# Filler matmuls on the tensor engine through the second scan and routing block, with a bf16 operand tile, a semaphore and a spare PSUM bank

A Trainium2 kernel in raw Bass, reviewed for correctness before it was run.

## The reference

~~~python
import numpy as np
import jax
import jax.numpy as jnp
def _softmax(x, axis=-1):
    return jax.nn.softmax(x, axis=axis)
def _gelu(x):
    return jax.nn.gelu(x, approximate=True)
def _silu(x):
    return jax.nn.silu(x)
def _sigmoid(x):
    return jax.nn.sigmoid(x)
def _layernorm(x, axis=-1, eps=1e-05):
    m = jnp.mean(x, axis=axis, keepdims=True)
    v = jnp.var(x, axis=axis, keepdims=True)
    return (x - m) / jnp.sqrt(v + eps)
def _scatter_add(tgt, idx, src, axis=0):
    return tgt.at[idx].add(src)
def _segment_sum(src, seg, n):
    return jax.ops.segment_sum(src, seg, n)
kernel_name = 'mk_adaln_attn_ffn_d1_seqx_r8_cedd83'
def setup_inputs(seed: int=0):
    np.random.seed(seed)
    _w = jnp.asarray
    def _rec_inputs():
        import jax
        import jax.numpy as jnp
        _rk = jax.random.key(seed)
        x = -1.528e-05 + 0.9999 * jax.random.normal(jax.random.fold_in(_rk, 1), (32, 128, 128), jnp.float32)
        _lenS = 128 - jax.random.randint(jax.random.fold_in(_rk, 7), (32,), 0, max(1, 128 // 4) + 1, jnp.int32)
        _lenS2 = 128 - jax.random.randint(jax.random.fold_in(_rk, 8), (32,), 0, max(1, 128 // 4) + 1, jnp.int32)
        cond_1024 = -0.00608245 + 1.00131 * jax.random.normal(jax.random.fold_in(_rk, 11), (32, 128), jnp.float32)
        return (x, cond_1024)
    x, cond_1024 = _rec_inputs()
    def _L0_cond_setup():
        import jax, jax.numpy as jnp
        import numpy as np
        LATENT = 128
        key = jax.random.key(seed)
        k1, k2, k3, k4 = jax.random.split(key, 4)
        B, T, D = (64, 64, LATENT)
        h_t = jax.random.normal(k1, (B, D), dtype=jnp.float32)
        z = jax.random.normal(k2, (B, T, D), dtype=jnp.float32)
        bound = 1.0 / np.sqrt(2 * D)
        W = jax.random.uniform(k3, (D, 2 * D), minval=-bound, maxval=bound, dtype=jnp.float32)
        b = jax.random.uniform(k4, (D,), minval=-bound, maxval=bound, dtype=jnp.float32)
        alpha = jnp.full((D,), 0.1, dtype=jnp.float32)
        return {'h_t': h_t, 'z': z, 'W': W, 'b': b, 'alpha': alpha}
    _L0_cond_all = _L0_cond_setup()
    _L0_cond_in = {k: v for k, v in _L0_cond_all.items() if k in ('W', 'b', 'alpha')}
    del _L0_cond_all
    def _L0_attn_setup():
        import jax, jax.numpy as jnp
        import numpy as np
        NUM_HEADS = 16
        MAX_REL = 128
        def _rel_embeds(table, q_len, k_len):
            dist = jnp.arange(q_len)[:, None] - jnp.arange(k_len)[None, :]
            idx = jnp.clip(dist, -MAX_REL, MAX_REL) + MAX_REL
            return table[idx]
        key = jax.random.key(seed)
        ks = jax.random.split(key, 11)
        B, T, E = (4, 128, 128)
        D = E // NUM_HEADS
        P = 2 * MAX_REL + 1
        s = 0.02
        return {'hidden_states': jax.random.normal(ks[0], (B, T, E), jnp.float32), 'Wq': jax.random.normal(ks[1], (E, E), jnp.float32) * s, 'bq': jax.random.normal(ks[2], (E,), jnp.float32) * s, 'Wk': jax.random.normal(ks[3], (E, E), jnp.float32) * s, 'bk': jax.random.normal(ks[4], (E,), jnp.float32) * s, 'Wv': jax.random.normal(ks[5], (E, E), jnp.float32) * s, 'bv': jax.random.normal(ks[6], (E,), jnp.float32) * s, 'Wo': jax.random.normal(ks[7], (E, E), jnp.float32) * s, 'bo': jax.random.normal(ks[8], (E,), jnp.float32) * s, 'rel_k_emb': jax.random.normal(ks[9], (P, D), jnp.float32) * s, 'rel_v_emb': jax.random.normal(ks[10], (P, D), jnp.float32) * s}
    _L0_attn_all = _L0_attn_setup()
    _L0_attn_in = {k: v for k, v in _L0_attn_all.items() if k in ('Wq', 'bq', 'Wk', 'bk', 'Wv', 'bv', 'Wo', 'bo', 'rel_k_emb', 'rel_v_emb')}
    del _L0_attn_all
    def _L0_cond2_setup():
        import jax, jax.numpy as jnp
        import numpy as np
        N, T, D, H = (128, 64, 128, 128)
        key = jax.random.key(seed)
        k1, k2, k3, k4 = jax.random.split(key, 4)
        x = jax.random.normal(k1, (N, T, D), dtype=jnp.float32)
        h0 = jax.random.normal(k2, (N, H), dtype=jnp.float32)
        Wx = jax.random.normal(k3, (D, H), dtype=jnp.float32) / np.sqrt(D)
        Wh = jax.random.normal(k4, (H, H), dtype=jnp.float32) / np.sqrt(H)
        b = jnp.zeros((H,), dtype=jnp.float32)
        return {'x': x, 'h0': h0, 'Wx': Wx, 'Wh': Wh, 'b': b}
    _L0_cond2_all = _L0_cond2_setup()
    _L0_cond2_in = {k: v for k, v in _L0_cond2_all.items() if k in ('Wx', 'Wh', 'b')}
    del _L0_cond2_all
    def _L0_ffn_setup():
        import jax, jax.numpy as jnp
        import numpy as np
        TOP_K = 2
        key = jax.random.key(seed)
        ks = jax.random.split(key, 5)
        B, N, C, FF, E = (2, 256, 128, 512, 8)
        x = jax.random.normal(ks[0], (B, N, C), dtype=jnp.float32)
        router_w = jax.random.normal(ks[1], (E, C), dtype=jnp.float32) * 0.02
        lim1 = np.sqrt(6.0 / (FF + C))
        expert_w1 = jax.random.uniform(ks[2], (E, FF, C), dtype=jnp.float32, minval=-lim1, maxval=lim1)
        expert_b1 = jnp.zeros((E, FF), dtype=jnp.float32)
        expert_w2 = jax.random.uniform(ks[3], (E, C, FF), dtype=jnp.float32, minval=-lim1, maxval=lim1)
        expert_b2 = jnp.zeros((E, C), dtype=jnp.float32)
        return {'x': x, 'router_w': router_w, 'expert_w1': expert_w1, 'expert_b1': expert_b1, 'expert_w2': expert_w2, 'expert_b2': expert_b2}
    _L0_ffn_all = _L0_ffn_setup()
    _L0_ffn_in = {k: v for k, v in _L0_ffn_all.items() if k in ('router_w', 'expert_w1', 'expert_b1', 'expert_w2', 'expert_b2')}
    del _L0_ffn_all
    return {'x': x, 'cond_1024': cond_1024, 'L0_cond_W': _L0_cond_in['W'], 'L0_cond_b': _L0_cond_in['b'], 'L0_cond_alpha': _L0_cond_in['alpha'], 'L0_attn_Wq': _L0_attn_in['Wq'], 'L0_attn_bq': _L0_attn_in['bq'], 'L0_attn_Wk': _L0_attn_in['Wk'], 'L0_attn_bk': _L0_attn_in['bk'], 'L0_attn_Wv': _L0_attn_in['Wv'], 'L0_attn_bv': _L0_attn_in['bv'], 'L0_attn_Wo': _L0_attn_in['Wo'], 'L0_attn_bo': _L0_attn_in['bo'], 'L0_attn_rel_k_emb': _L0_attn_in['rel_k_emb'], 'L0_attn_rel_v_emb': _L0_attn_in['rel_v_emb'], 'L0_cond2_Wx': _L0_cond2_in['Wx'], 'L0_cond2_Wh': _L0_cond2_in['Wh'], 'L0_cond2_b': _L0_cond2_in['b'], 'L0_ffn_router_w': _L0_ffn_in['router_w'], 'L0_ffn_expert_w1': _L0_ffn_in['expert_w1'], 'L0_ffn_expert_b1': _L0_ffn_in['expert_b1'], 'L0_ffn_expert_w2': _L0_ffn_in['expert_w2'], 'L0_ffn_expert_b2': _L0_ffn_in['expert_b2']}
def reference(x, cond_1024, L0_cond_W, L0_cond_b, L0_cond_alpha, L0_attn_Wq, L0_attn_bq, L0_attn_Wk, L0_attn_bk, L0_attn_Wv, L0_attn_bv, L0_attn_Wo, L0_attn_bo, L0_attn_rel_k_emb, L0_attn_rel_v_emb, L0_cond2_Wx, L0_cond2_Wh, L0_cond2_b, L0_ffn_router_w, L0_ffn_expert_w1, L0_ffn_expert_b1, L0_ffn_expert_w2, L0_ffn_expert_b2):
    import jax
    import jax.numpy as jnp
    def _L0_cond_ref(h_t, z, W, b, alpha):
        import jax, jax.numpy as jnp
        import numpy as np
        LATENT = 128
        D = h_t.shape[-1]
        Wh = W[:, :D]
        Wz = W[:, D:]
        leak = 1.0 - alpha
        def step(h, z_t):
            gate = jax.nn.sigmoid(h @ Wh.T + z_t @ Wz.T + b)
            h_new = jnp.tanh(h * leak + gate * z_t)
            return (h_new, h_new)
        _, hs = jax.lax.scan(step, h_t, jnp.swapaxes(z, 0, 1))
        return jnp.swapaxes(hs, 0, 1)
    def _L0_attn_ref(hidden_states, Wq, bq, Wk, bk, Wv, bv, Wo, bo, rel_k_emb, rel_v_emb):
        import jax, jax.numpy as jnp
        import numpy as np
        NUM_HEADS = 16
        MAX_REL = 128
        def _rel_embeds(table, q_len, k_len):
            dist = jnp.arange(q_len)[:, None] - jnp.arange(k_len)[None, :]
            idx = jnp.clip(dist, -MAX_REL, MAX_REL) + MAX_REL
            return table[idx]
        B, T, E = hidden_states.shape
        H = NUM_HEADS
        D = E // H
        scaling = jnp.sqrt(jnp.asarray(D, hidden_states.dtype))
        q = hidden_states @ Wq.T + bq
        k = hidden_states @ Wk.T + bk
        v = hidden_states @ Wv.T + bv
        qh = q.reshape(B, T, H, D).transpose(0, 2, 1, 3)
        kh = k.reshape(B, T, H, D).transpose(0, 2, 1, 3)
        vh = v.reshape(B, T, H, D).transpose(0, 2, 1, 3)
        score1 = jnp.einsum('bhqd,bhkd->bhqk', qh, kh)
        rel_k = _rel_embeds(rel_k_emb, T, T)
        s2 = jnp.einsum('bhqd,qkd->qbhk', qh, rel_k)
        s2 = s2.reshape(T, H, B, T).transpose(2, 1, 0, 3)
        scores = (score1 + s2) / scaling
        attn = jax.nn.softmax(scores, axis=-1)
        w1 = jnp.einsum('bhqk,bhkd->bhqd', attn, vh)
        rel_v = _rel_embeds(rel_v_emb, T, T)
        se = attn.reshape(B * H, T, T).transpose(1, 0, 2)
        w2 = jnp.einsum('qnk,qkd->qnd', se, rel_v)
        w2 = w2.reshape(T, H, B, D).transpose(2, 1, 0, 3)
        out = (w1 + w2).transpose(0, 2, 1, 3).reshape(B, T, E)
        return out @ Wo.T + bo
    def _L0_cond2_ref(x, h0, Wx, Wh, b):
        import jax, jax.numpy as jnp
        import numpy as np
        N, T, D, H = (128, 64, 128, 128)
        xp = jnp.einsum('ntd,dh->nth', x, Wx) + b
        def step(prev_h, xp_t):
            next_h = jnp.tanh(xp_t + prev_h @ Wh)
            return (next_h, next_h)
        _, h = jax.lax.scan(step, h0, jnp.swapaxes(xp, 0, 1))
        return jnp.swapaxes(h, 0, 1)
    def _L0_ffn_ref(x, router_w, expert_w1, expert_b1, expert_w2, expert_b2):
        import jax, jax.numpy as jnp
        import numpy as np
        TOP_K = 2
        router_logits = jnp.einsum('bnc,ec->bne', x, router_w)
        router_probs = jax.nn.softmax(router_logits, axis=-1)
        expert_weights, expert_idx = jax.lax.top_k(router_probs, TOP_K)
        expert_weights = expert_weights / (expert_weights.sum(axis=-1, keepdims=True) + 1e-09)
        h = jnp.einsum('bnc,efc->bnef', x, expert_w1) + expert_b1
        h = jax.nn.gelu(h, approximate=False)
        out_all = jnp.einsum('bnef,ecf->bnec', h, expert_w2) + expert_b2
        out_k = jnp.take_along_axis(out_all, expert_idx[..., None], axis=2)
        return (out_k * expert_weights[..., None]).sum(axis=2)
    x = x + _L0_attn_ref(_L0_cond_ref(cond_1024, x, L0_cond_W, L0_cond_b, L0_cond_alpha), L0_attn_Wq, L0_attn_bq, L0_attn_Wk, L0_attn_bk, L0_attn_Wv, L0_attn_bv, L0_attn_Wo, L0_attn_bo, L0_attn_rel_k_emb, L0_attn_rel_v_emb)
    x = x + _L0_ffn_ref(_L0_cond2_ref(x, cond_1024, L0_cond2_Wx, L0_cond2_Wh, L0_cond2_b), L0_ffn_router_w, L0_ffn_expert_w1, L0_ffn_expert_b1, L0_ffn_expert_w2, L0_ffn_expert_b2)
    return x
_drawn_inputs = setup_inputs
def setup_inputs(seed=0):
    import zlib
    import numpy as np
    out = dict(_drawn_inputs(seed))
    spreads = {'L0_cond_alpha': (0.10000000149011612, 0.6),
     'L0_cond2_b': (0.0, 0.1),
     'L0_ffn_expert_b1': (0.0, 0.1),
     'L0_ffn_expert_b2': (0.0, 0.1)}
    factors = {'L0_cond_W': 5.983,
     'L0_cond_b': 22.788,
     'L0_attn_Wq': 8.0,
     'L0_attn_bq': 21.374,
     'L0_attn_Wk': 8.0,
     'L0_attn_bk': 64.0,
     'L0_attn_Wv': 3.492,
     'L0_attn_bv': 3.392,
     'L0_attn_Wo': 2.963,
     'L0_attn_rel_k_emb': 24.8,
     'L0_attn_rel_v_emb': 8.0}
    for name, (base, spread) in spreads.items():
        noise = np.random.default_rng([zlib.crc32(name.encode()), seed]).standard_normal(out[name].shape)
        drawn = base * np.exp(spread * noise) if base else spread * noise
        out[name] = jnp.asarray(drawn.astype(out[name].dtype))
    for name, factor in factors.items():
        out[name] = (out[name] * factor).astype(out[name].dtype)
    return out
~~~

## The kernel before

This version passed the check below.

Parts that the change does not touch are left out, as marked.

~~~python
from contextlib import ExitStack
import concourse.bass as bass
from concourse import mybir
F32 = mybir.dt.float32
U32 = mybir.dt.uint32
I32 = mybir.dt.int32
ALU = mybir.AluOpType
ACT = mybir.ActivationFunctionType
AX = mybir.AxisListType
P = 128
B = 32
T = 128
D = 128
H = 16
DH = D // H
QUAD = 4
NHG = H // QUAD
BANK = 512
E = 8
FF = 512
FC = FF // P
TC = BANK // B
NCH = T // TC
JT = BANK // P
GB = 4
NG = B // GB
N = B * T
NT = N // P
CAP = N + P
NS = 72
NULL = NS - 2 * N // P
MT = NT + 1
REL = 2 * T - 1
def build(nc, a):
    with ExitStack() as ctx:
        def sb(name, shape, dt=F32):
            return ctx.enter_context(nc.sbuf_tensor(name, shape, dt))
        def sem(name):
            return ctx.enter_context(nc.semaphore(name))
        s2_dram = nc.dram_tensor("s2_scratch", (H * B, T, T), F32).ap()
        ident = sb("ident", [P, P])
        q_all = sb("q_all", [P, B, T])
        wz, wh = sb("wz", [P, D]), sb("wh", [P, D])
        wq, wk, wv, wo = (sb(n, [P, D]) for n in ("wq", "wk", "wv", "wo"))
        wx2, wh2 = sb("wx2", [P, D]), sb("wh2", [P, D])
        cols = sb("cols", [P, 6])
        bv_bc = sb("bv_bc", [P, D])
        leak = sb("leak", [P, 1])
        hs = sb("hs", [P, T, B])
        xT = q_all[:].rearrange("p b t -> p (b t)").rearrange("p (t b) -> p t b", b=B)
        TOT = hs[:].rearrange("p t b -> p (t b)").rearrange("p (b h d) -> p b h d", h=H, d=DH)
        att = ctx.enter_context(ExitStack())
        def sba(name, shape, dt=F32):
            return att.enter_context(nc.sbuf_tensor(name, shape, dt))
        k_all = sba("k_all", [P, B, T])
        KB = [sba(f"KB{i}", [P, QUAD, QUAD, T]) for i in range(2)]
        V9 = sba("V9", [P, B, H, DH + 1])
        relv = sba("relv", [P, T, DH])
        scan = ctx.enter_context(ExitStack())
        def sbs(name, shape, dt=F32):
            return scan.enter_context(nc.sbuf_tensor(name, shape, dt))
        xT1 = sbs("xT1", [P, T, B])
        h0 = sbs("h0", [P, B])
        xz = [sbs(f"xz{i}", [P, TC, B, 2]) for i in range(2)]
        gl = sbs("gl", [P, B, 2])
        pre = sbs("pre", [P, B, 2])
        mask = sbs("mask", [P, QUAD])
        RK = sbs("RK", [P, REL])
        QD = [sbs(f"QD{i}", [P, QUAD, QUAD, B]) for i in range(3)]
        SETS = 4
        stage = [sbs(f"s2stage{i}", [P, NHG, QUAD, T]) for i in range(SETS)]
        banks = ctx.enter_context(nc.psum_tensor("banks", [P, 8 * BANK], F32))
        ps = [banks[:, i * BANK:(i + 1) * BANK] for i in range(8)]
        s_scan_in = sem("scan_inputs_loaded")
        s_x = [sem(f"inputs_loaded{i}") for i in range(2)]
        s_xz = [sem(f"paired_inputs_loaded{i}") for i in range(2)]
        s_att_in = sem("projection_inputs_loaded")
        s_late = sem("attention_weights_loaded")
        s_leak = sem("leak_ready")
        s_gpre = sem("gate_sums_ready")
        s_gate = sem("gate_ready")
        s_pre = sem("tanh_input_ready")
        s_h = sem("state_ready")
        s_qps = sem("query_sums_ready")
        s_kps = sem("key_sums_ready")
        s_qd = sem("query_blocks_ready")
        s_qf = sem("queries_copied")
        s_kf = sem("keys_copied")
        s_s2 = sem("relative_scores_ready")
        s_s2c = sem("relative_scores_copied")
        s_s2w = [sem(f"relative_scores_written{i}") for i in range(SETS)]
        s_vps = sem("value_sums_ready")
        s_vf = sem("values_copied")
        s2_out = s2_dram.rearrange("(g n) q k -> n g q k", g=NHG)
        VG = B // 4
        NQ = T // QUAD
        def state(t):
            return hs[:, t, :] if t >= 0 else h0[:]
        def relk_window(j, t):
            return RK[32 * j:32 * j + 32, T - 1 - t:2 * T - 1 - t]
        def quad(G):
            return slice(QUAD * G, QUAD * G + QUAD)
        with nc.Block() as block:
            @block.sync
            def _(sp):
                for dst, src in ((wz[:], a["wz"]), (wh[:], a["wh"]), (h0[:], a["condT"]), (cols[:], a["cols"])):
                    sp.dma_start(dst, src).then_inc(s_scan_in, 16)
                sp.dma_start(xT1[:, 0:TC, :], a["xT"][:, 0:TC, :]).then_inc(s_x[0], 16)
                sp.dma_start(xz[0][:], a["xz"][:, 0:TC]).then_inc(s_xz[0], 16)
                sp.dma_start(RK[:], a["rk"]).then_inc(s_att_in, 16)
# ... lines 111 to 131 left out
            def _(pe):
                pe.wait_ge(s_scan_in, 16 * 4)
                def project(w, bank, G):
                    return pe.matmul(ps[bank][:, 0:QUAD * B], w[:], hs[:, quad(G), :], start=True, stop=True)
                def input_sums(G):
                    if G == 0 or G == QUAD:
                        pe.wait_ge(s_x[G // QUAD], 16)
                    pe.matmul(ps[G % 2][:, 0:QUAD * B], wz[:], xT1[:, quad(G), :], start=True, stop=False,
                              skip_group_check=True)
                def query_sums(G):
                    if G == 0:
# ... lines 143 to 150 left out
                def scores(t):
# ... lines 152 to 156 left out
                    for j in range(QUAD):
                        mm = pe.matmul(ps[4 + j][:, tl * T:(tl + 1) * T],
                                       QD[G % 3][32 * j:32 * j + 32, tl].rearrange("p h b -> p (h b)"),
                                       relk_window(j, t), start=True, stop=True, tile_position=(32 * j, 0))
                    if tl == QUAD - 1:
                        mm.then_inc(s_s2, 1)
                input_sums(0)
                for t in range(T):
                    SG, k = t // QUAD, t % QUAD
                    G = SG - 2
                    if t:
                        pe.wait_ge(s_h, t)
                    pe.matmul(ps[SG % 2][:, k * B:(k + 1) * B], wh[:], state(t - 1), start=False, stop=True,
                              skip_group_check=True).then_inc(s_gpre, 1)
                    if k == 0 and SG >= 1:
                        query_sums(SG - 1)
# ... lines 173 to 192 left out
                for g in range(VG):
                    if g >= 2:
                        pe.wait_ge(s_vf, g - 1)
                    for j in range(4):
                        mm = pe.matmul(ps[g % 2][:, j * D:(j + 1) * D], hs[:, :, 4 * g + j], wv[:],
                                       start=True, stop=True)
                    mm.then_inc(s_vps, 1)
            @block.scalar
# ... lines 201 to 225 left out
            def _(dve):
# ... lines 227 to 239 left out
                def copy_scores(G, x):
# ... lines 241 to 244 left out
                    dve.tensor_copy(stage[G % SETS][:, 2 * x:2 * x + 2].rearrange("p g q k -> p (g q k)"),
                                    banks[:, (4 + 2 * x) * BANK:(6 + 2 * x) * BANK]).then_inc(s_s2c, 1)
                for t in range(T):
                    SG, k = t // QUAD, t % QUAD
                    G = SG - 2
# ... lines 250 to 276 left out
        with ExitStack() as st4:
            def sb4(name, shape, dt=F32):
                return st4.enter_context(nc.sbuf_tensor(name, shape, dt))
            HH = H // 2
            UG = 2 * GB
            NU = NG * UG
            RING = 4
            LEAD = 3
            PAIRS = B // 2
            QL = 32
            QJ = T // QL
            JOBS = 4
            QPJ = QL // JOBS
            GBH = GB * H
            PT = [sb4(f"PT{i}", [P, GBH // 2, T // 2, 2, 2]) for i in range(2)]
            s2t = [sb4(f"s2t{i}", [P, HH, T]) for i in range(RING)]
            sc = [sb4(f"sc{i}", [P, HH, T]) for i in range(RING)]
            mx = [sb4(f"mx{i}", [P, HH]) for i in range(RING)]
            w1e = sb4("w1e", [P, BANK])
            w2e = sb4("w2e", [P, GBH, QL])
            w2q = [sb4(f"w2q{i}", [P, H, 32]) for i in range(2)]
# ... lines 298 to 331 left out
            with nc.Block() as block:
# ... lines 333 to 386 left out
                def _(pe):
                    def content_scores(U):
# ... lines 389 to 394 left out
                        for j in range(2 * half, 2 * half + 2):
                            mm = pe.matmul(ps[j][:], q_all[32 * j:32 * j + 32, b, :],
                                           KB[g % 2][32 * j:32 * j + 32, :, b % GB, :], start=True, stop=True,
                                           tile_position=(32 * j, 0))
                        mm.then_inc(s_s1, 1)
# ... lines 400 to 408 left out
                    def value_product(b):
                        S = 2 * b + 2
# ... lines 411 to 415 left out
                        for h in range(H):
                            i, j = h // QJ, h % QJ
                            bh = b % GB * H + h
                            mm = pe.matmul(ps[6][32 * j:32 * j + DH + 1, i * T:(i + 1) * T], V9[:, b, h, :],
                                           PT[b // GB % 2][:, bh // 2, :, bh % 2, :], start=True, stop=True,
                                           tile_position=(0, 32 * j))
                        mm.then_inc(s_w1, 1)
                    def relative_product(g, k, bank):
                        for ql in range(k * QPJ, (k + 1) * QPJ):
                            for j in range(QJ):
                                q = QL * j + ql
                                mm = pe.matmul(ps[bank][32 * j:32 * j + DH, ql % QPJ * GBH:(ql % QPJ + 1) * GBH],
                                               relv[:, T - 1 - q, :], PT[g % 2][:, :, q // 2, :, q % 2],
                                               start=True, stop=True, tile_position=(0, 32 * j))
                        mm.then_inc(s_w2, 1)
                    def turn_values(b):
# ... lines 432 to 508 left out
                def _(act):
                    act.preload_act_table_set("exp_and_others")
                    def numerators(U):
# ... lines 512 to 515 left out
                        for x in range(2):
                            act.wait_ge(s_tr, 2 * U + x + 1)
                            act.activation(flat[:, (2 * u + x) * BANK:(2 * u + x + 1) * BANK], ps[4 + x][:], ACT.Exp,
                                           scale=DH ** -0.5).then_inc(s_exp, 1)
                    def copy_relative(g, k, bank, done):
# ... lines 521 to 530 left out
                            b = (S - 2) // 2
                            act.wait_ge(s_w1, b + 1)
                            if b:
                                act.wait_ge(s_w1t, b)
                            act.activation(w1e[:], ps[6][:], ACT.Copy).then_inc(s_e6, 1)
                        if g >= 1 and s % 2:
                            copy_relative(g - 1, s // 2, 6, s_e6)
                    for k in range(JOBS):
                        copy_relative(NG - 1, k, k, s_e2)
        att.close()
        x1r = sb("x1r", [P, NT, D])
        with ExitStack() as st5:
            OT = st5.enter_context(nc.sbuf_tensor("OT", [P, B, T], F32))
            s_tt = sem("attention_outputs_turned")
            s_ot = sem("attention_outputs_copied")
            s_y = sem("output_projection_ready")
            s_x1 = sem("residual_ready")
            s_x1t = sem("residual_transposed")
            s_x1r = sem("residual_rows_ready")
            with nc.Block() as block:
                @block.scalar
                def _(act):
                    for c in range(NCH):
                        act.wait_ge(s_tt, c + 1)
                        act.activation(OT[:, 4 * c:4 * c + 4, :], ps[c % 4][:].rearrange("p (b t) -> p b t", t=T),
                                       ACT.Copy).then_inc(s_ot, 1)
                    for c in range(NCH):
                        act.wait_ge(s_x1t, c + 1)
                        act.activation(x1r[:, c * JT:(c + 1) * JT, :], ps[c][:].rearrange("p (j d) -> p j d", d=D),
                                       ACT.Copy).then_inc(s_x1r, 1)
                @block.tensor
                def _(pe):
                    for c in range(NCH + 1):
                        if c < NCH:
                            if c >= 4:
                                pe.wait_ge(s_ot, c - 3)
                            for j in range(4):
                                mm = pe.transpose(ps[c % 4][:, j * T:(j + 1) * T],
                                                  TOT[:, 4 * c + j].rearrange("p h d -> p (h d)"), ident[:])
                            mm.then_inc(s_tt, 1)
                        if c >= 1:
                            n = c - 1
                            pe.wait_ge(s_ot, n + 1)
                            if n >= 4:
                                pe.wait_ge(s_x1, n - 3)
                            pe.matmul(ps[4 + n % 4][:], wo[:], OT[:, 4 * n:4 * n + 4, :].rearrange("p b t -> p (b t)"),
                                      start=True, stop=True).then_inc(s_y, 1)
                    pe.wait_ge(s_x1, NCH)
                    for n in range(NCH):
                        x1 = xT[:, n * TC:(n + 1) * TC, :].rearrange("p t b -> p (t b)")
                        for j in range(JT):
                            mm = pe.transpose(ps[n][:, j * P:(j + 1) * P], x1[:, j * P:(j + 1) * P], ident[:])
                        mm.then_inc(s_x1t, 1)
                @block.vector
                def _(dve):
                    for c in range(NCH):
                        at = xT[:, :, 4 * c:4 * c + 4].rearrange("p t b -> p b t")
                        dve.wait_ge(s_y, c + 1)
                        dve.scalar_tensor_tensor(out=at, in0=ps[4 + c % 4][:].rearrange("p (b t) -> p b t", t=T),
                                                 scalar=cols[:, 4:5], in1=at,
                                                 op0=ALU.add, op1=ALU.add).then_inc(s_x1, 1)
        xg_dram = nc.dram_tensor("expert_inputs", (E * CAP + NULL * P, D + 1), F32).ap()
        yg_dram = nc.dram_tensor("expert_outputs", (2 * N + (E + NULL) * P, D), F32).ap()
        h2 = [sb(f"h2_{i}", [P, TC, B]) for i in range(2)]
        w1a = sb("w1a", [P, E, FF + FC])
        w2all = sb("w2all", [P, E, FC * D + D])
        rwT = sb("rwT", [P, E])
        upper = sb("upper", [P, P])
        ones = sb("ones", [P, P])
        iota = sb("iota", [P, E])
        ebase = sb("ebase", [P, E])
        mult = sb("mult", [P, MT])
        tri = sb("tri", [P, E, E])
        tiles = sb("tiles", [P, NS])
        padid = sb("padid", [P, E + NULL])
        destf = sb("destf", [P, 2 * JT])
        pad = sb("pad", [P, E + NULL, D + 1])
        wts = sb("wts", [P, 2, NT])
        tab = sb("tab", [P, 2, NS], I32)
        tabf = sb("tabf", [P, 2, NS])
        ends = sb("ends", [P, E], I32)
        cnt = sb("cnt", [P, E])
        ge = sb("ge", [P, NS, E])
        gm = sb("gm", [P, NS, E])
        gt = sb("gt", [P, E, MT])
        nt = sb("nt", [P, E])
        nte = sb("nte", [P, E, E])
        cum = sb("cum", [P, E])
        adj = sb("adj", [P, E])
        rows = [sb(f"rows{i}", [P, 2 * JT, D + 1]) for i in range(2)]
        slotu = [sb(f"slotu{i}", [P, 2 * JT], U32) for i in range(2)]
        top = sb("top", [P, JT, 8])
        topi = sb("topi", [P, JT, 8], U32)
        topf = sb("topf", [P, JT, 8])
        lg = sb("lg", [P, JT, E])
        lgc = sb("lgc", [P, JT, E])
        ex = sb("ex", [P, JT, E])
        small = sb("small", [P, 4, JT])
        sel = sb("sel", [P, 2, JT, E])
        both = sb("both", [P, JT, E])
        exs = sb("exs", [P, 2, JT, E])
        er = sb("er", [P, 2, JT])
        pos = sb("pos", [P, JT, E])
        offs = sb("offs", [P, JT + 1, E])
        slotf = sb("slotf", [P, 2, JT])
        s_c2 = sem("scan2_state_loaded")
        s_rin = sem("router_inputs_loaded")
        s_win = sem("expert_weights_loaded")
        s_r = sem("scan2_sums_ready")
        s_h2 = sem("scan2_state_ready")
        s_pad = sem("padding_rows_ready")
        s_null = sem("unused_tiles_written")
        s_lg = sem("logits_ready")
        s_rt = sem("state_rows_ready")
        s_v = sem("routing_chain")
        s_ea = sem("router_shift_ready")
        s_eb = sem("router_exp_ready")
        s_sel = sem("choices_ready")
        s_pos = sem("positions_ready")
        s_slot = sem("rows_and_slots_ready")
        s_sc = sem("rows_scattered")
        s_scd = sem("chunk_scattered")
        s_slotf = sem("slot_numbers_ready")
        s_init = sem("routing_start_values_set")
        s_tab = sem("tile_table_ready")
        s_end = sem("expert_ends_ready")
        s_spass2 = sem("sync_ends_wait_passed")
        s_fill = sem("padding_scattered")
        s_rpass = sem("gpsimd_routing_wait_passed")
        VLINKS = 18
        def before(r, j):
            return h2[r][:, j - 1, :] if j else h2[1 - r][:, TC - 1, :]
        def steps2(eng, step):
            step(0, 0, True, False)
            step(0, 1, True, True)
            with eng.Fori(1, NCH // 2) as i:
                for r in range(2):
                    step(i, r, True, True)
            step(NCH // 2, 0, False, True)
        with nc.Block() as block:
            @block.sync
            def _(sp):
                sp.dma_start(h2[1][:, TC - 1, :], a["condT"]).then_inc(s_c2, 16)
                for dst, src in ((rwT[:], a["rwT"]), (upper[:], a["upper"]),
                                 (iota[:], a["iota"].partition_broadcast(P)),
                                 (ebase[:], a["ebase"].partition_broadcast(P)),
                                 (mult[:], a["mult"].partition_broadcast(P)),
                                 (tri[:].rearrange("p a b -> p (a b)"), a["tri"].partition_broadcast(P)),
                                 (tiles[:], a["tiles"].partition_broadcast(P)),
                                 (padid[:], a["padid"]), (destf[:], a["dest"])):
                    sp.dma_start(dst, src).then_inc(s_rin, 16)
                sp.dma_start(w1a[:, :, 0:FF], a["w1T"]).then_inc(s_win, 16)
                sp.dma_start(w1a[:, :, FF:], a["b1c"]).then_inc(s_win, 16)
                sp.dma_start(w2all[:, :, 0:FC * D], a["w2T"].rearrange("p e f d -> p e (f d)")).then_inc(s_win, 16)
                for e in range(E):
                    sp.dma_start(w2all[:, e, FC * D:], a["b2"][e].partition_broadcast(P)).then_inc(s_win, 16)
                sp.wait_ge(s_pad, 1)
                sp.dma_start(xg_dram[E * CAP:, :].rearrange("(n p) w -> p n w", p=P), pad[:, E:, :]).then_inc(s_null, 16)
                sp.wait_ge(s_null, 16)
                sp.wait_ge(s_win, 16 * (3 + E))
                sp.wait_ge(s_end, 1)
                sp.sem_inc(s_spass2, 1)
                for e in range(E):
                    end = sp.value_load(ends[0:1, e:e + 1], min_val=0, max_val=E * CAP - P)
                    sp.dma_start(xg_dram[bass.ds(end, P), :], pad[:, e, :]).then_inc(s_fill, 16)
                sp.wait_ge(s_fill, 16 * E)
            @block.tensor
            def _(pe):
                pe.wait_ge(s_c2, 16)
                def step(i, r, scan_on, route_on):
                    m = i * 2 + r
                    o = 1 - r
                    if not scan_on:
                        pe.wait_ge(s_h2, T + 1)
                    if isinstance(m, int) and m == 1:
                        pe.wait_ge(s_rin, 144)
                        pe.wait_ge(s_init, 1)
                    for j in range(TC):
                        if scan_on:
                            t = m * TC + j
                            pe.matmul(ps[j % 2][:, 0:B], wx2[:], xT[:, bass.ds(t, 1), :], start=True, stop=False)
                            pe.wait_ge(s_h2, t + 1)
                            pe.matmul(ps[j % 2][:, 0:B], wh2[:], before(r, j), start=False, stop=True)\
                              .then_inc(s_r, 1)
                        if not route_on:
                            continue
                        c = m - 1
                        if 2 <= j < 2 + JT:
                            k = j - 2
                            if k == 0:
                                pe.wait_ge(s_slot, c + 1)
                            tile = h2[o][:].rearrange("p t b -> p (t b)")[:, k * P:(k + 1) * P]
                            mm = pe.matmul(ps[2][:, k * E:(k + 1) * E], tile, rwT[:], start=True, stop=True)
                            if k == JT - 1:
                                mm.then_inc(s_lg, 1)
                            mm = pe.transpose(ps[3][:, k * P:(k + 1) * P], tile, ident[:])
                            if k == JT - 1:
                                mm.then_inc(s_rt, 1)
                        if j == 10:
                            pe.wait_ge(s_sel, c + 1)
                            chosen = both[:].rearrange("p j e -> p (j e)")
                            pe.matmul(ps[4][:, 0:JT * E], upper[:], chosen, start=True, stop=True)
                            pe.matmul(ps[4][:, JT * E:2 * JT * E], ones[:], chosen, start=True, stop=True)\
                              .then_inc(s_pos, 1)
                steps2(pe, step)
            @block.scalar
            def _(act):
                act.sem_inc(s_h2, 1)
                act.preload_act_table_set("exp_and_others")
                act.wait_ge(s_c2, 16)
                def step(i, r, scan_on, route_on):
                    m = i * 2 + r
                    for j in range(TC):
                        if scan_on:
                            t = m * TC + j
                            act.wait_ge(s_r, t + 1)
                            act.activation(h2[r][:, j, :], ps[j % 2][:, 0:B], ACT.Tanh,
                                           bias=cols[:, 5:6]).then_inc(s_h2, 1)
                        if route_on and j == 9:
                            act.wait_ge(s_ea, m)
                            act.activation(ex[:], lg[:], ACT.Exp).then_inc(s_eb, 1)
                steps2(act, step)
            @block.gpsimd
            def _(pool):
                pool.sem_inc(s_scd, 2)
                pool.wait_ge(s_rin, 144)
                pool.memset(ones[:], 1.0)
                pool.memset(pad[:, :, 0:D], 0.0)
                pool.tensor_copy(pad[:, :, D].bitcast(U32), padid[:]).then_inc(s_pad, 1)
                def step(i, r, scan_on, route_on):
                    if not route_on:
                        return
                    m = i * 2 + r
                    c = m - 1
                    o = 1 - r
                    pool.wait_ge(s_slot, c + 2)
                    pool.sem_inc(s_rpass, 1)
                    for k in range(2 * JT):
                        pool.indirect_dma_start(xg_dram, bass.IndirectOffsetOnAxis(slotu[o][:, k:k + 1], 0),
                                                rows[o][:, k, :], None).then_inc(s_sc, 16)
                    pool.wait_ge(s_sc, (c + 1) * (16 * 2 * JT))
                    pool.sem_inc(s_scd, 1)
                steps2(pool, step)
            @block.vector
            def _(dve):
                dve.sem_inc(s_slot, 1)
                dve.wait_ge(s_rin, 144)
                dve.wait_ge(s_pad, 1)
                dve.tensor_copy(offs[:, 0, :], ebase[:]).then_inc(s_init, 1)
                dve.wait_ge(s_init, 1)
                def step(i, r, scan_on, route_on):
                    if not route_on:
                        return
                    m = i * 2 + r
                    c = m - 1
                    o = 1 - r
                    k = [0]
                    def link(op):
                        k[0] += 1
                        op.then_inc(s_v, 1)
                        dve.wait_ge(s_v, c * VLINKS + k[0])
                    def over_e(v):
                        return v.unsqueeze(len(v.shape)).broadcast_to([*v.shape, E])
                    dve.wait_ge(s_lg, c + 1)
                    link(dve.tensor_copy(lgc[:], ps[2][:, 0:JT * E].rearrange("p (j e) -> p j e", e=E)))
                    dve.tensor_reduce(small[:, 0, :], lgc[:], AX.X, ALU.max)
                    for j in range(JT):
                        op = dve.max(top[:, j, :], lgc[:, j, :])
                    link(op)
                    dve.tensor_tensor(lg[:], lgc[:], over_e(small[:, 0, :]), ALU.subtract).then_inc(s_ea, 1)
                    for j in range(JT):
                        op = dve.max_index(topi[:, j, :], top[:, j, :], lgc[:, j, :])
                    link(op)
                    link(dve.tensor_copy(topf[:], topi[:]))
                    for x in range(2):
                        op = dve.tensor_tensor(sel[:, x], iota[:].unsqueeze(1).broadcast_to([P, JT, E]),
                                               topf[:, :, x:x + 1].broadcast_to([P, JT, E]), ALU.is_equal)
                    link(op)
                    dve.tensor_tensor(both[:], sel[:, 0], sel[:, 1], ALU.add).then_inc(s_sel, 1)
                    dve.wait_ge(s_rt, c + 1)
                    dve.wait_ge(s_scd, c + 1)
                    for x in range(2):
                        dve.tensor_copy(rows[o][:, x * JT:(x + 1) * JT, 0:D], ps[3][:].rearrange("p (j d) -> p j d", d=D))
                    link(dve.tensor_copy(rows[o][:, :, D].bitcast(U32), destf[:]))
                    link(dve.tensor_scalar(destf[:], destf[:], float(BANK), None, ALU.add))
                    dve.wait_ge(s_eb, c + 1)
                    dve.tensor_reduce(small[:, 0, :], ex[:], AX.X, ALU.add)
                    link(dve.tensor_tensor(exs[:], sel[:], ex[:].unsqueeze(1).broadcast_to([P, 2, JT, E]), ALU.mult))
                    link(dve.tensor_reduce(er[:], exs[:], AX.X, ALU.add))
                    link(dve.tensor_tensor(small[:, 1, :], er[:, 0], er[:, 1], ALU.add))
                    link(dve.scalar_tensor_tensor(out=small[:, 2, :], in0=small[:, 0, :], scalar=1e-9,
                                                  in1=small[:, 1, :], op0=ALU.mult, op1=ALU.add))
                    link(dve.reciprocal(small[:, 3, :], small[:, 2, :]))
                    dve.tensor_tensor(wts[:, :, bass.ds(c * JT, JT)], er[:],
                                      small[:, 3, :].unsqueeze(1).broadcast_to([P, 2, JT]), ALU.mult)
                    dve.wait_ge(s_pos, c + 1)
                    totals = ps[4][:, JT * E:2 * JT * E].rearrange("p (j e) -> p j e", e=E)
                    for j in range(JT):
                        link(dve.tensor_tensor(offs[:, j + 1, :], offs[:, j, :], totals[:, j, :], ALU.add))
                    link(dve.tensor_tensor(pos[:], ps[4][:, 0:JT * E].rearrange("p (j e) -> p j e", e=E),
                                           offs[:, 0:JT, :], ALU.add))
                    dve.tensor_copy(offs[:, 0, :], offs[:, JT, :])
                    link(dve.tensor_tensor(exs[:], sel[:], pos[:].unsqueeze(1).broadcast_to([P, 2, JT, E]), ALU.mult))
                    assert k[0] == VLINKS, k
                    dve.tensor_reduce(slotf[:], exs[:], AX.X, ALU.add).then_inc(s_slotf, 1)
                    dve.wait_ge(s_slotf, c + 1)
                    dve.tensor_copy(slotu[o][:], slotf[:].rearrange("p x j -> p (x j)")).then_inc(s_slot, 1)
                    dve.wait_ge(s_slot, c + 2)
                steps2(dve, step)
                n = [0]
                def tlink(op):
                    n[0] += 1
                    op.then_inc(s_tab, 1)
                    dve.wait_ge(s_tab, n[0])
                dve.tensor_copy(ends[:], offs[:, 0, :]).then_inc(s_end, 1)
                tlink(dve.tensor_tensor(cnt[:], offs[:, 0, :], ebase[:], ALU.subtract))
                tlink(dve.tensor_tensor(gt[:], cnt[:].unsqueeze(2).broadcast_to([P, E, MT]),
                                        mult[:].unsqueeze(1).broadcast_to([P, E, MT]), ALU.is_gt))
                tlink(dve.tensor_reduce(nt[:], gt[:], AX.X, ALU.add))
                dve.tensor_scalar(adj[:], nt[:], float(-P), float(CAP), ALU.mult, ALU.add)
                tlink(dve.tensor_tensor(nte[:], tri[:], nt[:].unsqueeze(1).broadcast_to([P, E, E]), ALU.mult))
                tlink(dve.tensor_reduce(cum[:], nte[:], AX.X, ALU.add))
                tlink(dve.tensor_tensor(ge[:], tiles[:].unsqueeze(2).broadcast_to([P, NS, E]),
                                        cum[:].unsqueeze(1).broadcast_to([P, NS, E]), ALU.is_ge))
                tlink(dve.tensor_tensor(gm[:], ge[:], adj[:].unsqueeze(1).broadcast_to([P, NS, E]), ALU.mult))
                dve.tensor_reduce(tabf[:, 0, :], ge[:], AX.X, ALU.add)
                tlink(dve.tensor_reduce(tabf[:, 1, :], gm[:], AX.X, ALU.add))
                dve.tensor_scalar(tabf[:, 0, :], tabf[:, 0, :], float(E - 1), None, ALU.min)
                tlink(dve.scalar_tensor_tensor(out=tabf[:, 1, :], in0=tiles[:], scalar=float(P), in1=tabf[:, 1, :],
                                               op0=ALU.mult, op1=ALU.add))
                tlink(dve.tensor_copy(tab[:], tabf[:]))
        RX = 8
        xr = [sb(f"xr{i}", [P, D + 1]) for i in range(RX)]
        yr = [sb(f"yr{i}", [P, D]) for i in range(RX)]
        xt = [sb(f"xt{i}", [P, P]) for i in range(2)]
        w1b = [sb(f"w1b{i}", [P, FF + FC]) for i in range(2)]
        w2b = [sb(f"w2b{i}", [P, FC * D + D]) for i in range(2)]
        hid = [sb(f"hid{i}", [P, FC, P]) for i in range(2)]
        s_xr = [sem(f"tile_rows_loaded{i}") for i in range(RX)]
        s_ys = [sem(f"tile_outputs_scattered{i}") for i in range(RX)]
        s_tx = sem("tile_transposed")
        s_xt = sem("tile_columns_ready")
        s_w1 = sem("first_weights_ready")
        s_up = sem("hidden_sums_ready")
        s_hid = sem("hidden_ready")
        s_dn = sem("output_sums_ready")
        s_yr = sem("tile_outputs_ready")
        s_w2r = sem("second_weights_ready")
        s_tpass = sem("gpsimd_tile_wait_passed")
        s_lpass = sem("sync_tile_wait_passed")
        s_apass = sem("scalar_output_wait_passed")
        def over_tiles(eng, step):
            for k in range(RX):
                step(0, k, k, True, True)
            with eng.Fori(1, NS // RX - 1) as i:
                for k in range(RX):
                    step(i, k, i * RX + k, True, True)
            for k in range(RX):
                i = NS // RX - 1
                step(i, k, i * RX + k, k < RX - 1, k < RX - 2)
        with nc.Block() as block:
            @block.sync
            def _(sp):
# ... lines 894 to 901 left out
                with sp.Fori(1, NS // RX) as i:
                    for k in range(RX):
                        load(i, k, True)
            @block.tensor
            def _(pe):
# ... lines 907 to 912 left out
                def up(k, s):
# ... lines 914 to 916 left out
                    for f in range(FC):
                        mm = pe.matmul(ps[2 + k % 2][:, f * P:(f + 1) * P], w1b[k % 2][:, f * P:(f + 1) * P], xt[k % 2][:],
                                       start=True, stop=True)
                    mm.then_inc(s_up, 1)
                turn(0, 0, 0)
# ... lines 922 to 972 left out
            def _(dve):
# ... lines 974 to 988 left out
                def step(i, k, s, has_next, has_second):
# ... lines 990 to 993 left out
                    dve.wait_ge(s_dn, s + 3)
                    if not (isinstance(i, int) and i == 0):
                        dve.wait_ge(s_ys[k], i * 16)
                    dve.wait_ge(s_w2r, s + 1)
                    dve.tensor_tensor(yr[k][:], ps[4 + k % 2][:, 0:D], w2b[k % 2][:, FC * D:], ALU.add).then_inc(s_yr, 1)
                over_tiles(dve, step)
        RY = 4
# ... lines 1001 to 1047 left out
def kernel(x, cond_1024, L0_cond_W, L0_cond_b, L0_cond_alpha, L0_attn_Wq, L0_attn_bq, L0_attn_Wk, L0_attn_bk,
# ... lines 1049 to 1057 left out
    arrays = {
# ... lines 1059 to 1068 left out
        "mask": np.tile(np.eye(QUAD, dtype=np.float32), (P // QUAD, 1)),
# ... lines 1070 to 1088 left out
    a = {n: nc.dram_tensor(f"in_{n}", v.shape, mybir.dt.from_np(v.dtype), kind="ExternalInput").ap()
         for n, v in arrays.items()}
    a["out"] = nc.dram_tensor("out_rows", (T * B, D), F32, kind="ExternalOutput").ap()
# ... lines 1092 to 1095 left out
~~~

## The change

The second recurrent scan issues one short matmul pair per step and then waits for the scalar engine's tanh, so the PE array is mostly idle and its clock gate holds it at the low rate. The change fills those waits with a bf16 128x128x512 matmul on a constant tile, `unread`, into bank 7, whose result nobody uses. The filler is left out on the steps that directly follow routing matmuls or transposes. One vector-engine memset, signalled through `s_un`, prepares the operand, and the results of the kernel should stay as they were.

~~~diff
--- before.py
+++ after.py
@@ -1,8 +1,9 @@
 from contextlib import ExitStack
 import concourse.bass as bass
 from concourse import mybir
 F32 = mybir.dt.float32
+BF16 = mybir.dt.bfloat16
 U32 = mybir.dt.uint32
 I32 = mybir.dt.int32
 ALU = mybir.AluOpType
 ACT = mybir.ActivationFunctionType
@@ -632,8 +633,10 @@
         er = sb("er", [P, 2, JT])
         pos = sb("pos", [P, JT, E])
         offs = sb("offs", [P, JT + 1, E])
         slotf = sb("slotf", [P, 2, JT])
+        unread = sb("unread", [P, BANK], BF16)
+        s_un = sem("unread_operand_set")
         s_c2 = sem("scan2_state_loaded")
         s_rin = sem("router_inputs_loaded")
         s_win = sem("expert_weights_loaded")
         s_r = sem("scan2_sums_ready")
@@ -696,8 +699,11 @@
                 sp.wait_ge(s_fill, 16 * E)
             @block.tensor
             def _(pe):
                 pe.wait_ge(s_c2, 16)
+                pe.wait_ge(s_un, 1)
+                def keep_busy():
+                    pe.matmul(ps[7][:], unread[:, 0:P], unread[:], start=True, stop=True)
                 def step(i, r, scan_on, route_on):
                     m = i * 2 + r
                     o = 1 - r
                     if not scan_on:
@@ -708,8 +714,10 @@
                     for j in range(TC):
                         if scan_on:
                             t = m * TC + j
                             pe.matmul(ps[j % 2][:, 0:B], wx2[:], xT[:, bass.ds(t, 1), :], start=True, stop=False)
+                            if not route_on or not (3 <= j < 3 + JT or j == 11):
+                                keep_busy()
                             pe.wait_ge(s_h2, t + 1)
                             pe.matmul(ps[j % 2][:, 0:B], wh2[:], before(r, j), start=False, stop=True)\
                               .then_inc(s_r, 1)
                         if not route_on:
@@ -772,8 +780,9 @@
                     pool.sem_inc(s_scd, 1)
                 steps2(pool, step)
             @block.vector
             def _(dve):
+                dve.memset(unread[:], 1.0).then_inc(s_un, 1)
                 dve.sem_inc(s_slot, 1)
                 dve.wait_ge(s_rin, 144)
                 dve.wait_ge(s_pad, 1)
                 dve.tensor_copy(offs[:, 0, :], ebase[:]).then_inc(s_init, 1)
~~~

## The check

The check is the build for the chip, then a run in the instruction-level simulator with its race detector on. The run must end, and the outputs must be finite and agree with the reference within bounds. The ways it can end:

A. it passes
B. a data race: two accesses to the same memory (SBUF, PSUM or DRAM) that nothing orders, a PSUM bank conflict among them
C. a semaphore race: a wait that different increments can meet, or an increment or clear that is not ordered with a wait and can change what the wait sees
D. deadlock or hang: instructions wait on each other for ever, whether the build finds the cycle, the simulator stops, or the run times out
E. NaN or inf turns up in an output or on the way
F. wrong values: finite, but they differ from the reference by more than the check allows
G. a read of memory that was never written or still holds another tile's data, or an access out of bounds
H. the build refuses the kernel: no space, an operand or instruction that the hardware rules do not allow, or a check of the builder such as low-precision accumulation
I. the chip stops the program with an error

## The review, before the run

**PSUM bank 7 (most exposed).** `keep_busy` writes all 512 fp32 columns of `ps[7]`, which is exactly one 2 KiB bank.
- Inside this block the PE otherwise writes `ps[0]` and `ps[1]` (scan), `ps[2]` (logits), `ps[3]` (row transposes) and `ps[4]` (positions). ACT reads `ps[j % 2]`; DVE reads `ps[2]`, `ps[3]` and `ps[4]`. No engine but the PE touches bank 7, so no collision arises here.
- In the block before, `ps[n]` for n = 7 is filled by the last residual transposes and read by ACT's last copy into `x1r`. No semaphore wait in the new block covers that read, so the end of the earlier `nc.Block()` must order it. The passing version already leans on block ends for bank and SBUF reuse: `ps[0]` is rewritten after only `s_c2`. Bank 7 differs in being the last one ACT reads, so this is the place that deserves the least trust.
- The expert block is again separated by a block end, and the visible matmuls there use banks 2 to 5.

**Repeated writes of bank 7.** Successive fillers overwrite one another with no wait. All are on the PE, whose matmuls complete in program order, and the scan pair already writes `ps[j % 2]` twice with no semaphore on the first write.

**Open accumulation group.** The filler lands between the `wx2` matmul (`start=True, stop=False`) and the `wh2` matmul (`start=False, stop=True`). The Trainium skill's PSUM page says a starting matmul clears written-bits only in its own bank and quadrants. Bank 7's start therefore leaves the bits of banks 0 and 1 alone, and the state sums survive. A group check kept per bank has nothing to object to.

**Operand and `s_un`.** `dve.memset(unread[:], 1.0).then_inc(s_un, 1)` is DVE's first instruction in the block and waits on nothing. `pe.wait_ge(s_un, 1)` stands before the first step. There is one increment, one wait and no clear, all outside the `Fori`. The memset covers all 128x512 elements, so `unread[:, 0:P]` and `unread[:]` read no unset bytes. Nobody writes the tile again.

**Other semaphores.** `keep_busy` increments nothing. `s_r` still rises once per scan step, and PE's wait `s_h2 >= t + 1` still matches ACT's initial increment plus one per tanh. The routing counts (`s_lg`, `s_rt`, `s_pos`, `s_sel`, `s_slot`) are untouched. No new cycle appears: PE depends on DVE's memset only, and that depends on nothing in the block.

**Reuse of `ps[0]` and `ps[1]`.** Step t writes `ps[t % 2]` after step t-1 waited for `s_h2 >= t`, meaning tanh t-2 is done. The filler comes after the `wx2` write and does not move that wait.

**Trip counts.** Step (0,0) has no routing and issues 16 fillers. The seven other scan steps skip j = 3 to 6 and j = 11, giving 11 each. The total is 16 + 77 = 93 matmuls, with none in the tail step where `scan_on` is false. That cannot cause a timeout. The condition uses Python values only, so tracing inside the `Fori` is sound.

**Space.** `unread` takes 1 KiB per partition. Long-lived tensors come to about 37 KiB, `x1r` to 16 KiB, and the routing and weight tensors to about 68 KiB. The expert tiles add about 22 KiB, for roughly 143 KiB before the final block's buffers, against about 208 KiB usable. The tighter attention phase has ended by then. One more semaphore should stay within the 256 on the core, of which some are reserved.

**Address reuse.** `unread` falls on bytes that an attention tile, probably `PT`, held two blocks earlier. The intervening block ends order that.

**Operand rules and numerics.** Both operands are bf16, the output is fp32 in PSUM, M = 128 and N = 512, all legal. Each result is 128.0, which is finite and never read. The fp32 path is unchanged.

Chances: A 93%, B 3%, C 0.5%, D 0.5%, E 0.5%, F 0.5%, G 0.5%, H 1%, I 0.5%.

Forecast: A

## The result

The version passed the check. It also gave the right result on a Trainium2 chip.

## An earlier try

An earlier version of this change produced NaN or inf:

~~~text
NonfiniteError: x1r has 137 nan elements, 0.20904541015625%
~~~

From that version to this one:

~~~diff
--- before.py
+++ after.py
@@ -628,18 +628,20 @@
         ex = sb("ex", [P, JT, E])
         small = sb("small", [P, 4, JT])
         sel = sb("sel", [P, 2, JT, E])
         both = sb("both", [P, JT, E])
         exs = sb("exs", [P, 2, JT, E])
         er = sb("er", [P, 2, JT])
         pos = sb("pos", [P, JT, E])
         offs = sb("offs", [P, JT + 1, E])
         slotf = sb("slotf", [P, 2, JT])
+        unread = sb("unread", [P, BANK], BF16)
+        s_un = sem("unread_operand_set")
         s_c2 = sem("scan2_state_loaded")
         s_rin = sem("router_inputs_loaded")
         s_win = sem("expert_weights_loaded")
         s_r = sem("scan2_sums_ready")
         s_h2 = sem("scan2_state_ready")
         s_pad = sem("padding_rows_ready")
         s_null = sem("unused_tiles_written")
         s_lg = sem("logits_ready")
         s_rt = sem("state_rows_ready")
@@ -653,19 +655,18 @@
         s_scd = sem("chunk_scattered")
         s_slotf = sem("slot_numbers_ready")
         s_init = sem("routing_start_values_set")
         s_tab = sem("tile_table_ready")
         s_end = sem("expert_ends_ready")
         s_spass2 = sem("sync_ends_wait_passed")
         s_fill = sem("padding_scattered")
         s_rpass = sem("gpsimd_routing_wait_passed")
         VLINKS = 18
-        busy = x1r[:, 0:2, :].rearrange("p n d -> p (n d)").bitcast(BF16)
         def before(r, j):
             return h2[r][:, j - 1, :] if j else h2[1 - r][:, TC - 1, :]
         def steps2(eng, step):
             step(0, 0, True, False)
             step(0, 1, True, True)
             with eng.Fori(1, NCH // 2) as i:
                 for r in range(2):
                     step(i, r, True, True)
             step(NCH // 2, 0, False, True)
@@ -693,20 +694,21 @@
                 sp.wait_ge(s_end, 1)
                 sp.sem_inc(s_spass2, 1)
                 for e in range(E):
                     end = sp.value_load(ends[0:1, e:e + 1], min_val=0, max_val=E * CAP - P)
                     sp.dma_start(xg_dram[bass.ds(end, P), :], pad[:, e, :]).then_inc(s_fill, 16)
                 sp.wait_ge(s_fill, 16 * E)
             @block.tensor
             def _(pe):
                 pe.wait_ge(s_c2, 16)
+                pe.wait_ge(s_un, 1)
                 def keep_busy():
-                    pe.matmul(ps[7][:], ident[:].bitcast(BF16)[:, 0:P], busy, start=True, stop=True)
+                    pe.matmul(ps[7][:], unread[:, 0:P], unread[:], start=True, stop=True)
                 def step(i, r, scan_on, route_on):
                     m = i * 2 + r
                     o = 1 - r
                     if not scan_on:
                         pe.wait_ge(s_h2, T + 1)
                     if isinstance(m, int) and m == 1:
                         pe.wait_ge(s_rin, 144)
                         pe.wait_ge(s_init, 1)
                     for j in range(TC):
@@ -773,18 +775,19 @@
                     pool.sem_inc(s_rpass, 1)
                     for k in range(2 * JT):
                         pool.indirect_dma_start(xg_dram, bass.IndirectOffsetOnAxis(slotu[o][:, k:k + 1], 0),
                                                 rows[o][:, k, :], None).then_inc(s_sc, 16)
                     pool.wait_ge(s_sc, (c + 1) * (16 * 2 * JT))
                     pool.sem_inc(s_scd, 1)
                 steps2(pool, step)
             @block.vector
             def _(dve):
+                dve.memset(unread[:], 1.0).then_inc(s_un, 1)
                 dve.sem_inc(s_slot, 1)
                 dve.wait_ge(s_rin, 144)
                 dve.wait_ge(s_pad, 1)
                 dve.tensor_copy(offs[:, 0, :], ebase[:]).then_inc(s_init, 1)
                 dve.wait_ge(s_init, 1)
                 def step(i, r, scan_on, route_on):
                     if not route_on:
                         return
                     m = i * 2 + r
~~~

## Which parts matter

Each of these was run through the same check:

- the change without its part at lines 776 to 776 (from `dve.sem_inc(s_slot, 1)`) of the kernel before: deadlocked ("DeadlockException: Deadlock detected! / simulate(): machine quiescent with 64 timeline(s) still parked — deadlock: /   core 0 I-7266: parked on SemWait { wait: SyncWait { sync_type: semaphore, id: 178, ant_name: Some("expert_ends_ready"), wait_mode: sem_ge_imm, wait_value: Some(1), wait_reg: None }, receive_overhead_ns: 0 }")

## Why

**The operand's bits.** The earlier try streamed `busy = x1r[:, 0:2, :].rearrange("p n d -> p (n d)").bitcast(BF16)`. That view is 128 x 2 x 128 fp32 words, or 65,536 bf16 halves, and 137 / 65,536 is the reported 0.20904541015625%. So the run failed on the operand as read, and the message names no output.

The upper half of a finite fp32 word is a finite bf16. The lower half is mantissa bits in no particular pattern. A bf16 is NaN when its exponent is all ones and its mantissa is not zero, which is 254 of 65,536 patterns. Over 32,768 lower halves that predicts about 127 NaNs, close to 137. The residual itself could therefore be perfectly good fp32.

The passing version fills its own tile with `dve.memset(unread[:], 1.0).then_inc(s_un, 1)`. Every element is 1.0, and each filler sum over K = 128 is 128.0.

**The new semaphore.** `pe.wait_ge(s_un, 1)` comes before PE's first scan matmul in this block, and the memset is the only increment of `s_un`. The run without the memset deadlocked. In code order:
- SP reaches `sp.wait_ge(s_end, 1)`, the wait the tool printed.
- DVE raises `s_end` at `dve.tensor_copy(ends[:], offs[:, 0, :])`, after `steps2(dve, step)`.
- The first routing step on DVE begins with `dve.wait_ge(s_lg, c + 1)`.
- PE raises `s_lg` inside its steps, all after `pe.wait_ge(s_un, 1)`.

SP thus waits for DVE, DVE for PE, and PE for an increment that no instruction makes. The printed SP wait is the far end of the chain, and the links between come from the code. With the memset present, DVE issues it before any wait of its own in this block, so the chain does not form.

**Bank 7.** The filler writes `ps[7][:]`, 512 fp32 columns, one whole bank. In this block the scan uses `ps[j % 2]` and the routing uses banks 2, 3 and 4. ACT reads bank 7 in the block before, at its last copy into `x1r`; the block boundary separates the two, and the race detector raised nothing. A filler aimed at `ps[4]` could overwrite position sums before DVE reads them; not run.

**The open sum.** The filler stands between the `wx2` matmul (`start=True, stop=False`) and the `wh2` matmul (`start=False, stop=True`). Its own `start=True` would be harmful in `ps[j % 2]`: the state sum's first half would be lost or overwritten (not run). The Trainium skill's PSUM page confines that clear to the bank being written, and bank 7 is neither 0 nor 1.

**Counts.** `keep_busy` increments nothing, so `s_r` and `s_h2` keep their one increment per scan step.

**Not settled.** No run shows PE without its wait on `s_un`, or the filler in another bank. No time was printed, so whether the fillers speed up the scan is open.

## On a chip

The result states that this version also gave the right values on a Trainium2 chip, so correctness there rests on a run. Neither pass says whether the array clock stays high: the Trainium skill's TensorE page ties that clock to recent array activity, but no timing is shown.

## The review in hindsight

The forecast was right. The step that decided it was the bank inventory together with the open sum: "Bank 7's start therefore leaves the bits of banks 0 and 1 alone, and the state sums survive." The semaphore count, "There is one increment, one wait and no clear", matches the run without the memset, which stopped for want of that one increment.

The review touched the point on which the earlier try failed without naming it. It noted that the memset covers the whole tile and that each result is "128.0, which is finite and never read". In the earlier try a result that nobody reads did not help, because the operand itself was checked, so what mattered was that the memset of 1.0 makes the operand finite.

One weak spot is the address remark, "probably `PT`", which is a guess that no printed line fixes. The conclusion drawn from it, that block ends order the reuse, does not depend on which tile it was.

## What to carry to other kernels

When work is added only to keep an engine busy, check its operands as strictly as real ones: the earlier try failed on NaN in an operand whose product nobody used. An fp32 tensor bitcast to bf16 can yield NaN patterns from its low halves even when every fp32 value is finite, so use a tile filled with a finite constant. Check that the wait for that tile has an increment, and that nothing ahead of that increment depends on the waiting engine; the run without the increment deadlocked, and the tool named a wait on a different semaphore. Give a `start=True` matmul placed inside an open sum a different PSUM bank, and check which other instructions use that bank.
